# A change to a kernel

A Trainium2 kernel in raw Bass. Each change is traced through the code before it is run; then its result is given, and at the end why.

## The inputs

From the reference program:

~~~python
kernel_name = 'mk_flamingo_gated_d1_seqx_r4_1c35ac'
~~~

The reference program's inputs, by name, type and shape:

~~~text
x: float32 [32, 128, 512]
ctx_2048: float32 [32, 128, 512]
g_xattn: float32 [1]
g_ffn: float32 [1]
L0_xattn_Wq: float32 [512, 128]
L0_xattn_Wkv: float32 [1024, 128]
L0_xattn_Wout: float32 [128, 512]
L0_xattn_bout: float32 [128]
L0_ffn_w_gate: float32 [2048, 512]
L0_ffn_w_up: float32 [2048, 512]
L0_ffn_w_down: float32 [512, 2048]
~~~

## The kernel

This version passes the check below. Parts that the changes do not touch are left out, as marked.

~~~python
import concourse.bass as bass
from concourse import mybir
from contextlib import ExitStack
# ... lines 4 to 9 stand in the diff
def gated_cross_attention_and_bitlinear_ffn(
    nc, x, ctx, g_xattn, g_ffn, WqT, WkvT, WoutT, bout, w_gateT, w_upT, w_downT, hadamard, eye, y
):
    B, C, N = x.shape
    HID = WqT.shape[1]
    D = 64
    H = HID // D
    NP = H // 2
    NT = N // 128
    FF = w_gateT.shape[1]
    FC = FF // 128
    FS = FF // 512
    LN_EPS = 1e-5
    Q_EPS = 1e-5
# ... lines 24 to 26 left out
    with cm:
        def sb(name, shape, dt):
            return cm.enter_context(nc.sbuf_tensor(name, shape, dt))
        def pb(name, shape, dt):
            return cm.enter_context(nc.psum_tensor(name, shape, dt))
        def sem(name):
            return cm.enter_context(nc.semaphore(name))
        eye32 = sb("eye32", [128, 128], F32)
        eye16 = sb("eye16", [128, 128], F16)
        had16 = sb("had16", [128, 128], F16)
        ones32 = sb("ones32", [128, 128], F32)
        wqkv_hi = sb("wqkv_hi", [C, 3 * HID], F16)
# ... lines 39 to 56 stand in the diff
        a_mv = sb("a_mv", [128, 2], F32)
        a_rs = sb("a_rs", [128, 2], F32)
        xn = sb("xn", [128, N], F32)
# ... lines 60 to 73 stand in the diff
        xb = sb("xb", [128, N], F32)
        y1 = sb("y1", [128, N], F32)
        c_stat = sb("c_stat", [128, 6], F32)
        c_mv = sb("c_mv", [128, 2], F32)
# ... lines 78 to 83 left out
        th = sb("th", [128, 2, 512], F32)
        hb = sb("hb", [128, 2, FF], F32)
        hT = sb("hT", [128, 2, FF], F16)
        hq = hb[:, 0, 0:FF // 2].bitcast(F16)
        hqT = hT[:, 0, :].bitcast(BF16).rearrange("p (a t) -> p a t", a=FC)
        yo = z[:, 1, :]
        psA = pb("psA", [128, 2, 512], F32)
        psS = pb("psS", [128, 2, 512], F32)
# ... lines 92 to 117 stand in the diff
        o_free = sem("o_free")
        xb_done = sem("xb_done")
        c_chain = sem("c_chain")
        c_var, c_rstd = sem("c_var"), sem("c_rstd")
# ... lines 122 to 126 left out
        xq_scale = sem("xq_scale")
        th_done = sem("th_done")
        fly_v, fly_p = sem("fly_v"), sem("fly_p")
# ... lines 130 to 137 stand in the diff
        for h in range(H):
            O_ORDER.append(("pv", h))
            if h % 2 == 0 and h:
                O_ORDER.append(("oT", h // 2 - 1))
        O_ORDER += [("oT", NP - 1), ("out", 0)]
        O_USES = len(O_ORDER)
# ... lines 144 to 150 left out
        C_USES = len(C_ORDER)
# ... lines 152 to 155 left out
        FLY = 4
        def at(eng, s, per, n, k):
            v = n * per + k
            if isinstance(v, int):
                if v > 0:
                    eng.wait_ge(s, v)
                return
            eng.wait_ge(s, v)
        def before(u, uses):
            return (0, u - 2) if u >= 2 else (-1, max(v for v in range(uses) if v % 2 == u % 2))
        def o_use(name, i):
            return O_ORDER.index((name, i))
        def c_use(name, i):
            return C_ORDER.index((name, i))
        def c_free_count(u):
            if u == C_USES - 1:
                return y_done, 1, 1
# ... lines 173 to 231 stand in the diff
            o = hb[:, 1 - s % 2, :].rearrange("p (g two w) -> p g two w", two=2, w=w)
            return a, o
        def butterfly_waits(eng, n, s):
            if s == 0:
                at(eng, c_free_v, C_FREES_V, n, c_free_count(c_use("up", FS - 1))[2])
                at(eng, hq_done, 1, n, 0)
# ... lines 238 to 276 stand in the diff
                    heads = slice(4 * g + odd, 4 * g + odd + 3, 2)
                    own = slice(D * odd, D * odd + D)
                    for part, dst in ((2, k1[0:D, heads, :]), (3, k1[D:2 * D, heads, :]), (0, q1[0:D, heads, :]),
# ... lines 280 to 293 stand in the diff
            G = nc.gpsimd
            G.memset(minus_half[:], -0.5).then_inc(half_done, 1)
            G.memset(ln_eps[:], LN_EPS).then_inc(half_done, 1)
            pool.wait_ge(half_done, 2)
            def a_norm(n, par, _):
                at(pool, a_chain, A_CHAIN, n, 2)
                G.tensor_tensor(a_rs[:, 0:1], a_mv[:, 1:2], ln_eps[:], ALU.add).then_inc(a_var, 1)
# ... lines 301 to 307 stand in the diff
                G.tensor_tensor(c_hl[:, 1, :], ct[:], c_hl[:, 0, :], ALU.subtract).then_inc(a_lo, 1)
            def b_xb(n, par, _):
                at(pool, o_free, O_USES, n, 0)
                at(pool, x_in, 16, n, 16)
                G.tensor_tensor(xb[:], xt[:, par, :], bo[:, 1:2].to_broadcast([128, N]), ALU.add).then_inc(xb_done, 1)
            def c_norm(n, par, _):
                at(pool, c_chain, C_CHAIN, n, 2)
                G.tensor_tensor(c_rs[:, 0:1], c_mv[:, 1:2], ln_eps[:], ALU.add).then_inc(c_var, 1)
                at(pool, c_var, 1, n, 1)
                G.tensor_tensor(c_rs[:, 1:2], c_rs[:, 0:1], minus_half[:], ALU.pow).then_inc(c_rstd, 1)
                at(pool, c_chain, C_CHAIN, n, 3)
                at(pool, out_done, 16, n, 0)
                for stage in range(2):
# ... lines 321 to 325 left out
                    G.tensor_tensor(o[:, :, 0, :], a[:, :, 0, :], a[:, :, 1, :], ALU.add).then_inc(z_chain, 1)
                    G.tensor_tensor(o[:, :, 1, :], a[:, :, 0, :], a[:, :, 1, :], ALU.subtract).then_inc(z_chain, 1)
            def c_fly(n, par, s):
# ... lines 329 to 336 stand in the diff
            V.memset(ones32[:], 1.0).then_inc(ones_done, 1)
# ... lines 338 to 355 stand in the diff
            link(V.tensor_copy(wo_hi, wo_in))
# ... lines 357 to 383 stand in the diff
                at(dve, a_chain, A_CHAIN, n, 1)
                V.memset(idle[:], 0.0)
                V.bn_aggr(a_mv[:], a_stat[:]).then_inc(a_chain, 1)
                at(dve, a_rstd, 1, n, 1)
# ... lines 388 to 415 stand in the diff
                    return
                u = o_use("pv", h)
                at(dve, o_filled, O_USES, n, u + 1)
                o = psO[:, u % 2, 0:NT * (D + 1)].rearrange("p (t d) -> p t d", t=NT)
                at(dve, o_free, O_USES, n, u)
                V.reciprocal(rsum[:].unsqueeze(2), o[:, :, D:D + 1]).then_inc(o_rsum, 1)
# ... lines 422 to 424 left out
                V.tensor_tensor(O[:, :, h * D:(h + 1) * D], o[:, :, 0:D],
                                rsum[:].unsqueeze(2).to_broadcast([128, NT, D]), ALU.mult).then_inc(o_free, 1)
            def b_oT(n, par, p):
                at(dve, o_hi, NP, n, p + 1)
                V.tensor_tensor(OT[:, 1, p, :], psO[:, o_use("oT", p) % 2, :], OT[:, 0, p, :],
                                ALU.subtract).then_inc(o_free, 1)
            def b_out(n, par, _):
# ... lines 432 to 434 left out
                V.scalar_tensor_tensor(y1[:], psO[:, (O_USES - 1) % 2, :], tg[:, 0:1], xb[:], ALU.mult,
                                       ALU.add).then_inc(o_free, 1)
# ... lines 437 to 484 left out
            def c_hT(n, par, q):
                at(dve, c_hi, 1 + FS, n, 2 + q)
                fl = slice(512 * q, 512 * q + 512)
                V.tensor_tensor(hT[:, 1, fl], psC[:, c_use("hT", q) % 2, :], hT[:, 0, fl],
                                ALU.subtract).then_inc(c_free_v, 1)
            def c_had2(n, par, q):
                at(dve, c_free_a, C_FREES_A, n, c_free_count(c_use("had2", q))[2])
                V.tensor_reduce(cs[:, 8 + q:9 + q], hb[:, 1, 512 * q:512 * q + 512], AX.X, ALU.max,
                                apply_absolute_value=True).then_inc(f2_max, 1)
            def c_hq(n, par, _):
                at(dve, f2_max, FS, n, FS)
                V.tensor_reduce(cs[:, 0:1], cs[:, 8:8 + FS], AX.X, ALU.max).then_inc(c_chain, 1)
                at(dve, c_chain, C_CHAIN, n, 9)
                V.tensor_scalar(cs[:, 1:2], cs[:, 0:1], 128.0 ** -0.5, Q_EPS, ALU.mult, ALU.max).then_inc(c_chain, 1)
                at(dve, c_chain, C_CHAIN, n, 10)
                V.reciprocal(cs[:, 2:3], cs[:, 1:2]).then_inc(c_chain, 1)
                V.tensor_scalar(cs[:, 7:8], cs[:, 1:2], ws[:, 7:8], None, ALU.mult).then_inc(c_chain, 1)
                at(dve, c_chain, C_CHAIN, n, 12)
                V.tensor_scalar(cs[:, 3:4], cs[:, 2:3], 127.0, 128.0 ** -0.5, ALU.mult, ALU.mult).then_inc(c_chain, 1)
                at(dve, c_chain, C_CHAIN, n, 13)
                at(dve, c_filled, C_USES, n, 0)
                V.tensor_scalar(hq, hb[:, 1, :], cs[:, 3:4], MAGIC, ALU.mult, ALU.add).then_inc(hq_done, 1)
            def c_hqT(n, par, q):
                u = c_use("hqT", q)
                at(dve, c_filled, C_USES, n, u + 1)
                V.tensor_scalar(hqT[:, 4 * q:4 * q + 4, :].rearrange("p a t -> p (a t)"),
                                psC[:, u % 2, 0:256].bitcast(F16), MAGIC, None, ALU.subtract).then_inc(c_free_v, 1)
            def c_down(n, par, _):
                at(dve, c_filled, C_USES, n, C_USES)
# ... lines 514 to 520 stand in the diff
        def _(act):
            S = nc.scalar
# ... lines 523 to 549 stand in the diff
                at(act, o_filled, O_USES, n, 0)
                S.copy(OT[:, 0, p, :], psO[:, u % 2, :]).then_inc(o_hi, 1)
            def c_zT(n, par, _):
                at(act, c_filled, C_USES, n, c_use("zT", 0) + 1)
                S.copy(zT[:, 0, :], psC[:, c_use("zT", 0) % 2, :]).then_inc(c_hi, 1)
            def c_had(n, par, _):
# ... lines 556 to 558 left out
            def c_gu(n, par, s):
# ... lines 560 to 562 left out
                S.activation(th[:, 0, :], psC[:, g % 2, :], ACT.Tanh, scale=cs[:, 4:5]).then_inc(th_done, 1)
            def c_hT(n, par, q):
                u = c_use("hT", q)
                at(act, c_filled, C_USES, n, u + 1)
                S.copy(hT[:, 0, 512 * q:512 * q + 512], psC[:, u % 2, :]).then_inc(c_hi, 1)
            def c_had2(n, par, q):
# ... lines 569 to 575 stand in the diff
            mm = nc.tensor.matmul
            def split(out, a_hi, a_lo, b_hi, b_lo, first=True, last=True):
                mm(out, a_hi, b_hi, start=first, stop=False)
# ... lines 579 to 629 stand in the diff
            def b_s(n, par, hj):
                h, jt = hj
                use = h * NT + jt
                if jt == 0 and h % 4 == 0:
                    at(pe, heads_in[h // 4], 16 * 12, n, 16 * 12)
                    at(pe, max_in[h // 4], 16, n, 16)
                off, u = before(use, S_USES)
                at(pe, p_done, S_USES, n, off * S_USES + u + 1)
                keys = slice(128 * jt, 128 * jt + 128)
                mm(psS[:, use % 2, :], k1[:, h, keys], q1[:, h, :], start=True, stop=False)
                mm(psS[:, use % 2, :], k2[:, h, keys], q2[:, h, :], start=False, stop=True).then_inc(s_filled, 1)
            def b_pv(n, par, hi):
                h, it = hi
                use = o_use("pv", h)
# ... lines 644 to 655 stand in the diff
                use = o_use("oT", p)
                off, u = before(use, O_USES)
                at(pe, o_free, O_USES, n, max(u, o_use("pv", 2 * p + 1)) + 1)
                for it in range(NT):
                    last = nc.tensor.transpose(psO[:, use % 2, 128 * it:128 * it + 128],
                                               O[:, it, 128 * p:128 * p + 128], eye32[:])
                last.then_inc(o_filled, 1)
            def b_out(n, par, _):
                use = o_use("out", 0)
                at(pe, o_free, O_USES, n, use)
                for p in range(NP):
                    last = split(psO[:, use % 2, :], wout_hi[:, p, :], wout_lo[:, p, :], OT[:, 0, p, :],
                                 OT[:, 1, p, :], p == 0, p == NP - 1)
                last.then_inc(o_filled, 1)
            def c_bank(n, name, i):
                use = c_use(name, i)
                off, u = before(use, C_USES)
# ... lines 673 to 675 left out
            def c_zT(n, par, _):
                out = c_bank(n, "zT", 0)
                at(pe, z_chain, 4, n, 4)
                for b in range(NT):
                    last = nc.tensor.transpose(out[:, 128 * b:128 * b + 128], z[:, 0, 128 * b:128 * b + 128], eye32[:])
                last.then_inc(c_filled, 1)
# ... lines 682 to 684 left out
            def c_had(n, par, _):
                out = c_bank(n, "had", 0)
                at(pe, c_free_v, C_FREES_V, n, 1)
                for b in range(NT):
                    last = hadamard128(out[:, 128 * b:128 * b + 128], zT, 128 * b)
                last.then_inc(c_filled, 1)
            def c_xqT(n, par, _):
                out = c_bank(n, "xqT", 0)
                at(pe, c_free_a, C_FREES_A, n, 1)
                for b in range(NT):
                    last = nc.tensor.transpose(out[:, 64 * b:64 * b + 64].bitcast(F16), xq[:, 128 * b:128 * b + 128],
                                               eye16[:])
                last.then_inc(c_filled, 1)
            def c_gu(n, par, s):
                if s == 0:
# ... lines 700 to 705 stand in the diff
            def c_hT(n, par, q):
                out = c_bank(n, "hT", q)
                if q == 0:
                    at(pe, fly_v, FLY, n, FLY)
                    at(pe, fly_p, FLY, n, FLY)
                for b in range(4):
                    last = nc.tensor.transpose(out[:, 128 * b:128 * b + 128],
                                               hb[:, 0, 512 * q + 128 * b:512 * q + 128 * b + 128], eye32[:])
                last.then_inc(c_filled, 1)
            def c_had2(n, par, q):
                out = c_bank(n, "had2", q)
                at(pe, c_free_v, C_FREES_V, n, c_free_count(c_use("hT", q))[2])
                for b in range(4):
                    last = hadamard128(out[:, 128 * b:128 * b + 128], hT, 512 * q + 128 * b)
                last.then_inc(c_filled, 1)
            def c_hqT(n, par, q):
                out = c_bank(n, "hqT", q)
                at(pe, hq_done, 1, n, 1)
                for b in range(4):
                    last = nc.tensor.transpose(out[:, 64 * b:64 * b + 64].bitcast(F16),
                                               hq[:, 512 * q + 128 * b:512 * q + 128 * b + 128], eye16[:])
                last.then_inc(c_filled, 1)
# ... lines 728 to 737 stand in the diff
           L0_ffn_w_gate, L0_ffn_w_up, L0_ffn_w_down):
    import numpy as np
    import concourse.bacc as bacc
# ... lines 741 to 758 left out
~~~

## The check

Each version is built for the chip and then run in the instruction-level simulator with its race detector on. The run must end, and the outputs must be finite and agree with the reference within bounds. A version can fail by a data race, a semaphore race, a deadlock, NaN or inf, wrong values, a read of memory that it has not written, or a refusal by the build. The simulator fills memory that was never written with NaN and refuses most reads of bytes that still belong to an earlier tile.

## Change 1, to the kernel above

~~~diff
--- before.py
+++ after.py
@@ -4,6 +4,7 @@
 F32 = mybir.dt.float32
 F16 = mybir.dt.float16
 BF16 = mybir.dt.bfloat16
+F8 = mybir.dt.float8e4
 ALU = mybir.AluOpType
 ACT = mybir.ActivationFunctionType
 AX = mybir.AxisListType
@@ -39,18 +40,20 @@
         wqkv_lo = sb("wqkv_lo", [C, 3 * HID], F16)
         wout_hi = sb("wout_hi", [128, NP, C], F16)
         wout_lo = sb("wout_lo", [128, NP, C], F16)
-        wg_t = sb("wg_t", [128, NT, FF], BF16)
-        wu_t = sb("wu_t", [128, NT, FF], BF16)
-        wd_t = sb("wd_t", [128, FC, N], BF16)
+        wg_t = sb("wg_t", [128, NT, FF], F8)
+        wu_t = sb("wu_t", [128, NT, FF], F8)
+        wd_t = sb("wd_t", [128, FC, N], F8)
         gates = sb("gates", [128, 2], F32)
         tg = sb("tg", [128, 2], F32)
         bo = sb("bo", [128, 2], F32)
         ws = sb("ws", [128, 16], F32)
+        w_abs_sum = sb("w_abs_sum", [128, 4], F32)
         minus_half = sb("minus_half", [128, 1], F32)
         ln_eps = sb("ln_eps", [128, 1], F32)
         idle = sb("idle", [128, 1], F32)
         shift = sb("shift", [128, 1], F32)
         magic = sb("magic", [128, 1], F32)
+        w_seen = sb("w_seen", [128, 1], F32)
         xt = sb("xt", [128, 2, N], F32)
         ct = sb("ct", [128, N], F32)
         a_stat = sb("a_stat", [128, 6], F32)
@@ -60,14 +63,16 @@
         x_hl = sb("x_hl", [128, 2, N], F16)
         c_hl = sb("c_hl", [128, 2, N], F16)
         qk = sb("qk", [128, 4, NP, N], F16)
-        vt = sb("vt", [128, 2, NT, H, D + 1], F32)
+        v_hi = sb("v_hi", [128, 2, NT, H, D + 1], F16)
+        v_lo = sb("v_lo", [128, 2, NT, H, D], F16)
         neg_max = sb("neg_max", [128, H, NT], F16)
         max_row = sb("max_row", [4 * NT, 2, 128], F16)
         k1 = sb("k1", [128, H, N], F16)
         q1 = sb("q1", [128, H, N], F16)
         k2 = sb("k2", [D + 1, H, N], F16)
         q2 = sb("q2", [D + 1, H, N], F16)
-        P = sb("P", [128, 2, NT, N], F32)
+        P = sb("P", [128, 2, 2 * N], F32)
+        P_hl = sb("P_hl", [128, 2, 2, NT, N], F16)
         rsum = sb("rsum", [128, NT], F32)
         O = sb("O", [128, NT, HID], F32)
         OT = sb("OT", [128, 2, NP, N], F16)
@@ -92,26 +97,24 @@
         psO = pb("psO", [128, 2, 512], F32)
         psC = pb("psC", [128, 2, 512], F32)
         consts_in, attn_w_in = sem("consts_in"), sem("attn_w_in")
-        ffn_w_in = [sem("ffn_w_in_0"), sem("ffn_w_in_1")]
         had_copied = sem("had_copied")
         attn_w_split = sem("attn_w_split")
-        ternary_done = sem("ternary_done")
+        raw_in = [sem("raw_in_0"), sem("raw_in_1"), sem("raw_in_2")]
+        raw_free, abs_done, ternary_done = sem("raw_free"), sem("abs_done"), sem("ternary_done")
         w_chain = sem("w_chain")
         w_rowsum, w_sum = sem("w_rowsum"), sem("w_sum")
-        ones_done, tanh_done, w_ready, half_done = sem("ones_done"), sem("tanh_done"), sem("w_ready"), sem("half_done")
+        ones_done, tb_done, tanh_done, w_ready, half_done = sem("ones_done"), sem("tb_done"), sem("tanh_done"), sem("w_ready"), sem("half_done")
         x_in, ctx_in, out_done = sem("x_in"), sem("ctx_in"), sem("out_done")
         a_chain = sem("a_chain")
         a_var, a_rstd = sem("a_var"), sem("a_rstd")
         a_hi, a_lo = sem("a_hi"), sem("a_lo")
         a_filled = sem("a_filled")
         a_split_hi = sem("a_split_hi")
-        a_split = sem("a_split")
-        a_vcopy = sem("a_vcopy")
-        a_max_done = sem("a_max_done")
-        max_row_done = sem("max_row_done")
+        a_free = sem("a_free")
         heads_in, max_in = [sem("heads_in_0"), sem("heads_in_1")], [sem("max_in_0"), sem("max_in_1")]
         s_filled = sem("s_filled")
         p_done = sem("p_done")
+        p_hi, p_lo = sem("p_hi"), sem("p_lo")
         o_filled = sem("o_filled")
         o_rsum = sem("o_rsum")
         o_hi = sem("o_hi")
@@ -130,8 +133,16 @@
         f2_max = sem("f2_max")
         hq_scale, hq_done = sem("hq_scale"), sem("hq_done")
         y_done = sem("y_done")
-        sync_passed = sem("sync_passed")
-        A_USES = 3 * NT + H * NT + 2
+        passed, pe_passed = sem("passed"), sem("pe_passed")
+        A_ORDER = [("q", 0), ("k", 0)]
+        for p in range(NP):
+            between = {1: [("v", p)], 3: [("q", p + 1)], 5: [("k", p + 1)]} if p < NP - 1 else {1: [("v", p)]}
+            for i in range(2 * NT):
+                A_ORDER += [("max", 2 * NT * p + i)] + between.get(i, [])
+            if p == NP // 2:
+                A_ORDER.insert(len(A_ORDER) - 7, ("row", 0))
+        A_ORDER += [("row", 1)]
+        A_USES = len(A_ORDER)
         S_USES = H * NT
         HALF = H * NT // 2
         O_ORDER = []
@@ -173,59 +184,70 @@
             mine = C_ORDER[u][0] in SCALAR_FREES
             count = sum((name in SCALAR_FREES) == mine for name, _ in C_ORDER[:u + 1])
             return (c_free_a, C_FREES_A, count) if mine else (c_free_v, C_FREES_V, count)
-        def max_use(i):
-            return 3 * NT + i + (1 if i >= HALF + SM_LEAD else 0)
+        def a_use(name, i):
+            return A_ORDER.index((name, i))
+        LAST_PROJECTION = max(u for u, (name, _) in enumerate(A_ORDER) if name in "qkv")
         def max_head(i):
             return 2 * (i // (2 * NT)) + i % 2
         def max_tile(i):
             return i // 2 % NT
-        SM_LEAD = 2
-        ROW_USE = [3 * NT + HALF + SM_LEAD, A_USES - 1]
+        LOADS = [(m, piece) for m in range(3) for piece in (0, 1, 2, 3, 0)]
+        W_STEPS = [("w_load", 0), ("w_load", 1), ("w_load", 2)]
+        for m in range(3):
+            i = 5 * m
+            W_STEPS += [("w_abs", i), ("w_load", i + 3), ("w_abs", i + 1), ("w_abs", i + 2), ("w_abs", i + 3),
+                        ("w_scale", m)]
+            for j in range(1, 5):
+                W_STEPS += [("w_round", i + j)] + ([("w_load", i + j + 3)] if i + j + 3 < len(LOADS) else [])
+        W_STEPS.append(("w_ready", 0))
         TICKS = H * NT
+        PV_LAG = 6
         PLAN = [[] for _ in range(TICKS)]
         for k in range(TICKS):
             PLAN[k].append((0, "b_s", (k // NT, k % NT)))
-            if k >= NT:
-                h = k // NT - 1
-                PLAN[k].append((0, "b_pv", (h, k % NT)))
-                if k % NT == NT - 1 and h % 2 == 0 and h:
-                    PLAN[k].append((0, "b_oT", h // 2 - 1))
-            else:
-                PLAN[k].append((-1, "b_pv", (H - 1, k)))
-        PLAN[3].append((-1, "b_oT", NP - 1))
-        PLAN[6].append((0, "b_xb", 0))
-        PLAN[0].append((1, "a_load", 0))
+            j = (k - PV_LAG) % TICKS
+            offset = 0 if k >= PV_LAG else -1
+            PLAN[k].append((offset, "b_pv", (j // NT, j % NT)))
+            if j % NT == NT - 1 and j // NT % 2 == 0 and j // NT:
+                PLAN[k].append((offset, "b_oT", j // NT // 2 - 1))
+        PLAN[PV_LAG - 1].append((-1, "b_oT", NP - 1))
+        PLAN[PV_LAG].insert(1, (-1, "b_out", 0))
+        PLAN[4].append((0, "b_xb", 0))
+        PLAN[0].append((0, "a_heads", 1))
         PLAN[1].append((0, "a_maxrow", 1))
-        PLAN[2].append((1, "a_norm", 0))
-        PLAN[4][1:1] = [(1, "a_proj", 0), (1, "a_proj", 1), (-1, "b_out", 0)]
-        for i in range(2, 3 * NT):
-            PLAN[5 + (i - 2) * 7 // (3 * NT - 2)].append((1, "a_proj", i))
-        for i in range(H * NT):
-            PLAN[12 + i * 20 // (H * NT)].append((1, "a_max", i))
-            if i == HALF + SM_LEAD - 1:
-                PLAN[12 + i * 20 // (H * NT)].append((1, "a_maxrow", 0))
-        PLAN[23].append((1, "a_heads", 0))
-        PLAN[31].append((1, "a_heads", 1))
-        for k, name, i in ([(7, "c_norm", 0), (9, "c_zT", 0), (10, "c_had", 0), (12, "c_xqT", 0)]
-                           + [(13 + s, "c_gu", s) for s in range(FS)]
-                           + [(17 + s, "c_fly", s) for s in range(FLY)]
-                           + [(21, "c_hT", 0), (22, "c_hT", 1), (22, "c_had2", 0), (23, "c_hT", 2),
-                              (23, "c_had2", 1), (24, "c_hT", 3), (24, "c_had2", 2), (25, "c_had2", 3), (26, "c_hq", 0)]
-                           + [(28 + q // 2, "c_hqT", q) for q in range(FS)] + [(30, "c_down", 0)]):
-            PLAN[k].append((-1, name, i))
+        PLAN[8].append((2, "a_load", 0))
+        for i, (name, j) in enumerate(A_ORDER[:-1]):
+            step = {"max": "a_max", "row": "a_maxrow"}.get(name, "a_proj")
+            PLAN[2 + i * (TICKS - 2) // (A_USES - 1)].append((1, step, (name, j) if step == "a_proj" else j))
+        PLAN[17].append((1, "a_heads", 0))
+        PLAN[30].append((2, "a_norm", 0))
+        C_START = PV_LAG + 2
+        for k, name, i in ([(0, "c_norm", 0), (2, "c_zT", 0), (3, "c_had", 0), (5, "c_xqT", 0)]
+                           + [(6 + s, "c_gu", s) for s in range(FS)]
+                           + [(10 + s, "c_fly", s) for s in range(FLY)]
+                           + [(15, "c_hT", 0), (16, "c_hT", 1), (17, "c_had2", 0), (18, "c_hT", 2),
+                              (19, "c_had2", 1), (20, "c_hT", 3), (21, "c_had2", 2), (22, "c_had2", 3), (23, "c_hq", 0)]
+                           + [(25 + q, "c_hqT", q) for q in range(FS)] + [(29, "c_down", 0)]):
+            k += C_START
+            PLAN[k % TICKS].insert(len(PLAN[k % TICKS]), (-1 - k // TICKS, name, i))
         def run(eng, steps_of):
-            def iteration(t, parity, elements=None):
-                for tick in PLAN:
+            def iteration(t, parity, check):
+                for k, tick in enumerate(PLAN):
                     for offset, name, i in tick:
-                        if name in steps_of and (elements is None or 0 <= t + offset < B):
+                        if name in steps_of and (not check or 0 <= t + offset < B):
                             steps_of[name](t + offset, (parity + offset) % 2, i)
-            for t in (-1, 0, 1):
-                iteration(t, t % 2, B)
-            with eng.Fori(2, B - 2, 2) as t:
-                iteration(t, 0)
-                iteration(t + 1, 1)
-            for t in range(B - 2, B + 1):
-                iteration(t, t % 2, B)
+                    if check and t in (-1, 0):
+                        part = (t + 1) * TICKS + k
+                        for name, i in W_STEPS[part * len(W_STEPS) // (2 * TICKS):(part + 1) * len(W_STEPS) // (2 * TICKS)]:
+                            if name in steps_of:
+                                steps_of[name](i)
+            for t in range(-2, 4):
+                iteration(t, t % 2, True)
+            with eng.Fori(4, B - 3, 2) as t:
+                iteration(t, 0, False)
+                iteration(t + 1, 1, False)
+            for t in range(B - 2, B + 2):
+                iteration(t, t % 2, True)
         def butterfly(s):
             w = 128 << s
             a = hb[:, s % 2, :].rearrange("p (g two w) -> p g two w", two=2, w=w)
@@ -238,39 +260,51 @@
             else:
                 at(eng, fly_v, FLY, n, s)
                 at(eng, fly_p, FLY, n, s)
+        def projected(u):
+            return sum(name in "qkv" for name, _ in A_ORDER[:u + 1])
+        def halves_of(tile, par):
+            name, i = tile
+            if name == "v":
+                return v_hi[:, par, i, :, 0:D], v_lo[:, par, i, :, :]
+            part = 0 if name == "q" else 2
+            return qk[:, part, i, :], qk[:, part + 1, i, :]
+        def shaped_as(dst, bank):
+            return bank if len(dst.shape) == 2 else bank.rearrange("p (h d) -> p h d", h=H)
         block = cm.enter_context(nc.Block())
-        raw = [P[:, :, :, :].rearrange("p a b c -> p (a b c)"), hb[:, :, :].rearrange("p a b -> p (a b)")]
-        RAW = 2 * FF
+        attn_raw = P[:, :, :].rearrange("p a b -> p (a b)")
+        raw = [hb[:, 0, :], hb[:, 1, :], hT[:, :, :].rearrange("p a f -> p (a f)").bitcast(F32)]
+        raw_abs = P_hl[:, 0, 0, :, :].rearrange("p t i -> p (t i)")
+        w_below = th[:, :, :].rearrange("p a f -> p (a f)").bitcast(BF16)
         TERNARY = [(w_gateT, wg_t), (w_upT, wu_t), (w_downT, wd_t)]
+        def piece_of(w, m, piece):
+            kk = FF // TERNARY[m][1].shape[2]
+            return w[:, piece * kk:(piece + 1) * kk, :]
         @block.sync
         def _(sp):
-            for dst, src in ((eye32[:], eye), (hb[:, 0, 0:128], hadamard),
+            for dst, src in ((eye32[:], eye), (th[:, 0, 0:128], hadamard),
                              (gates[:, 0:1], g_xattn.unsqueeze(0).to_broadcast([128, 1])),
                              (gates[:, 1:2], g_ffn.unsqueeze(0).to_broadcast([128, 1])),
                              (bo[:, 0:1], bout.unsqueeze(1))):
                 sp.dma_start(dst, src).then_inc(consts_in, 16)
-            sp.dma_start(raw[0][:, 0:HID], WqT).then_inc(attn_w_in, 16)
-            sp.dma_start(raw[0][:, HID:3 * HID], WkvT).then_inc(attn_w_in, 16)
-            sp.dma_start(raw[0][:, 3 * HID:3 * HID + NP * C].rearrange("p (a c) -> p a c", a=NP),
+            sp.dma_start(attn_raw[:, 0:HID], WqT).then_inc(attn_w_in, 16)
+            sp.dma_start(attn_raw[:, HID:3 * HID], WkvT).then_inc(attn_w_in, 16)
+            sp.dma_start(attn_raw[:, 3 * HID:3 * HID + NP * C].rearrange("p (a c) -> p a c", a=NP),
                          WoutT.rearrange("(a p) c -> p a c", p=128)).then_inc(attn_w_in, 16)
-            for m, (w, t) in enumerate(TERNARY):
-                if m == 0:
-                    sp.wait_ge(attn_w_split, 1)
-                    sp.wait_ge(had_copied, 1)
-                else:
-                    sp.wait_ge(ternary_done, m)
-                kk = RAW // t.shape[2]
-                wv = w.rearrange("(a p) f -> p a f", p=128)
-                for piece in range(2):
-                    sp.dma_start(raw[piece].rearrange("p (a f) -> p a f", a=kk),
-                                 wv[:, piece * kk:(piece + 1) * kk, :]).then_inc(ffn_w_in[piece], 16)
+            def w_load(i):
+                m, piece = LOADS[i]
+                w, t = TERNARY[m]
+                if i >= 3:
+                    sp.wait_ge(raw_free, i - 2)
+                sp.dma_start(raw[i % 3].rearrange("p (a f) -> p a f", f=t.shape[2]),
+                             piece_of(w.rearrange("(a p) f -> p a f", p=128), m, piece)).then_inc(raw_in[i % 3], 16)
             def a_load(n, par, _):
                 at(sp, xb_done, 1, n, -1)
                 sp.dma_start(xt[:, par, :], x[n]).then_inc(x_in, 16)
                 at(sp, a_lo, 2, n, 0)
                 sp.dma_start(ct[:], ctx[n]).then_inc(ctx_in, 16)
             def a_heads(n, par, g):
-                at(sp, a_split, 2 * NT, n, 2 * NT)
+                at(sp, a_free, A_USES, n, a_use("k", 2 * g + 1) + 1)
+                sp.sem_inc(passed, 1)
                 at(sp, s_filled, S_USES, n, (g + 1) * HALF - S_USES)
                 pairs = slice(g * NP // 2, (g + 1) * NP // 2)
                 for odd in range(2):
@@ -280,14 +314,14 @@
                                       (0, q1[D:2 * D, heads, :]), (2, k2[0:D, heads, :]), (1, q2[0:D, heads, :])):
                         sp.dma_start(dst, qk[own, part, pairs, :]).then_inc(heads_in[g], 16)
             def a_maxrow(n, par, g):
-                at(sp, max_row_done, 2, n, g + 1)
-                sp.sem_inc(sync_passed, 1)
+                at(sp, a_free, A_USES, n, a_use("row", g) + 1)
+                sp.sem_inc(passed, 1)
                 at(sp, s_filled, S_USES, n, (g + 1) * HALF - S_USES)
                 sp.dma_start(q2[D:D + 1, 4 * g:4 * g + 4, :], max_row[:, g, :]).then_inc(max_in[g], 16)
             def c_down(n, par, _):
                 at(sp, y_done, 1, n, 1)
                 sp.dma_start(y[n], yo).then_inc(out_done, 16)
-            run(sp, dict(a_load=a_load, a_heads=a_heads, a_maxrow=a_maxrow, c_down=c_down))
+            run(sp, dict(w_load=w_load, a_load=a_load, a_heads=a_heads, a_maxrow=a_maxrow, c_down=c_down))
             sp.wait_ge(out_done, 16 * B)
         @block.gpsimd
         def _(pool):
@@ -301,7 +335,7 @@
                 at(pool, a_var, 1, n, 1)
                 at(pool, a_hi, 3, n, 0)
                 G.tensor_tensor(a_rs[:, 1:2], a_rs[:, 0:1], minus_half[:], ALU.pow).then_inc(a_rstd, 1)
-                at(pool, a_filled, A_USES, n, 3 * NT - A_USES)
+                at(pool, a_filled, A_USES, n, LAST_PROJECTION + 1 - A_USES)
                 at(pool, a_hi, 3, n, 2)
                 G.tensor_tensor(x_hl[:, 1, :], xn[:], x_hl[:, 0, :], ALU.subtract).then_inc(a_lo, 1)
                 at(pool, a_hi, 3, n, 3)
@@ -329,8 +363,19 @@
                 butterfly_waits(pool, n, s)
                 a, o = butterfly(s)
                 G.tensor_tensor(o[:, :, 1, :], a[:, :, 0, :], a[:, :, 1, :], ALU.subtract).then_inc(fly_p, 1)
-            pool.wait_ge(w_ready, 1)
-            run(pool, dict(a_norm=a_norm, b_xb=b_xb, c_norm=c_norm, c_fly=c_fly))
+            def b_s(n, par, hj):
+                h, jt = hj
+                if jt % 2 == 0:
+                    return
+                c = (h * NT + jt) // 2
+                off, last = (0, h - 2) if h >= 2 else (-1, H + h - 2)
+                at(pool, o_filled, O_USES, n, off * O_USES + o_use("pv", last) + 1)
+                at(pool, p_hi, S_USES // 2, n, c + 1)
+                part = slice(jt - 1, jt + 1)
+                G.tensor_tensor(P_hl[:, h % 2, 1, part, :], P[:, c % 2, :].rearrange("p (t i) -> p t i", t=2),
+                                P_hl[:, h % 2, 0, part, :], ALU.subtract).then_inc(p_lo, 1)
+            pool.wait_ge(tb_done, 1)
+            run(pool, dict(b_s=b_s, a_norm=a_norm, b_xb=b_xb, c_norm=c_norm, c_fly=c_fly))
         @block.vector
         def _(dve):
             V = nc.vector
@@ -338,18 +383,18 @@
             V.memset(shift[:], EXP_SHIFT).then_inc(ones_done, 1)
             V.memset(magic[:], MAGIC).then_inc(ones_done, 1)
             V.memset(k2[D:D + 1, :, :], 1.0).then_inc(ones_done, 1)
-            V.memset(vt[:, :, :, :, D:D + 1].rearrange("p a t h o -> p (a t h) o"), 1.0).then_inc(ones_done, 1)
+            V.memset(v_hi[:, :, :, :, D:D + 1].rearrange("p a t h o -> p (a t h) o"), 1.0).then_inc(ones_done, 1)
             dve.wait_ge(consts_in, 16 * 5)
             V.tensor_copy(eye16[:], eye32[:]).then_inc(ones_done, 1)
-            V.tensor_copy(had16[:], hb[:, 0, 0:128]).then_inc(had_copied, 1)
+            V.tensor_copy(had16[:], th[:, 0, 0:128]).then_inc(had_copied, 1)
             links = [0]
             def link(ins):
                 links[0] += 1
                 ins.then_inc(w_chain, 1)
                 dve.wait_ge(w_chain, links[0])
             dve.wait_ge(attn_w_in, 16 * 3)
-            w_in = raw[0][:, 0:3 * HID]
-            wo_in = raw[0][:, 3 * HID:3 * HID + NP * C]
+            w_in = attn_raw[:, 0:3 * HID]
+            wo_in = attn_raw[:, 3 * HID:3 * HID + NP * C]
             wo_hi = wout_hi[:, :, :].rearrange("p a c -> p (a c)")
             wo_lo = wout_lo[:, :, :].rearrange("p a c -> p (a c)")
             link(V.tensor_copy(wqkv_hi[:], w_in))
@@ -357,27 +402,28 @@
             link(V.tensor_tensor(wqkv_lo[:], w_in, wqkv_hi[:], ALU.subtract))
             V.tensor_tensor(wo_lo, wo_in, wo_hi, ALU.subtract).then_inc(attn_w_split, 1)
             dve.wait_ge(tanh_done, 1)
-            link(V.tensor_tensor(bo[:, 1:2], bo[:, 0:1], tg[:, 0:1], ALU.mult))
-            below = k1[:, :, :].rearrange("p a f -> p (a f)").bitcast(BF16)
-            for m, (w, t) in enumerate(TERNARY):
-                kk = RAW // t.shape[2]
-                for piece in range(2):
-                    dve.wait_ge(ffn_w_in[piece], 16 * (m + 1))
-                    link(V.tensor_reduce(ws[:, 8 + piece:9 + piece], raw[piece], AX.X, ALU.add,
-                                         apply_absolute_value=True))
-                V.tensor_tensor(ws[:, 10:11], ws[:, 8:9], ws[:, 9:10], ALU.add).then_inc(w_rowsum, 1)
+            V.tensor_tensor(bo[:, 1:2], bo[:, 0:1], tg[:, 0:1], ALU.mult).then_inc(tb_done, 1)
+            dve.wait_ge(tb_done, 1)
+            dve.wait_ge(had_copied, 1)
+            def w_scale(m):
+                dve.wait_ge(abs_done, 4 * (m + 1))
+                V.tensor_reduce(ws[:, 12:13], w_abs_sum[:], AX.X, ALU.add).then_inc(w_rowsum, 1)
                 dve.wait_ge(w_sum, m + 1)
-                link(V.tensor_scalar(ws[:, m:m + 1], psO[:, 0, 0:1], 1.0 / (N * FF), Q_EPS, ALU.mult, ALU.max))
-                link(V.reciprocal(ws[:, 4 + m:5 + m], ws[:, m:m + 1]))
-                for piece in range(2):
-                    above = t[:, piece * kk:(piece + 1) * kk, :].rearrange("p a f -> p (a f)")
-                    link(V.tensor_scalar(above, raw[piece], ws[:, 4 + m:5 + m], 0.5, ALU.mult, ALU.is_gt))
-                    link(V.tensor_scalar(below, raw[piece], ws[:, 4 + m:5 + m], -0.5, ALU.mult, ALU.is_lt))
-                    link(V.tensor_tensor(above, above, below, ALU.subtract))
-                V.tensor_copy(ws[:, 11:12], ws[:, m:m + 1]).then_inc(ternary_done, 1)
-            link(V.tensor_scalar(ws[:, 4:7], ws[:, 0:3], 1.0 / 127.0, None, ALU.mult))
-            V.tensor_tensor(ws[:, 7:8], ws[:, 6:7], tg[:, 1:2], ALU.mult).then_inc(w_ready, 1)
-            dve.wait_ge(w_ready, 1)
+                link(V.tensor_scalar(ws[:, m:m + 1], psC[:, 0, 0:1], 1.0 / (N * FF), Q_EPS, ALU.mult, ALU.max))
+                link(V.tensor_scalar(ws[:, 4 + m:5 + m], ws[:, m:m + 1], 0.5, None, ALU.mult))
+                link(V.tensor_scalar(ws[:, 8 + m:9 + m], ws[:, m:m + 1], -0.5, None, ALU.mult))
+            def w_round(i):
+                m, piece = LOADS[i]
+                t = piece_of(TERNARY[m][1], m, piece).rearrange("p a f -> p (a f)")
+                dve.wait_ge(raw_in[i % 3], 16 * (i // 3 + 1))
+                link(V.tensor_scalar(w_below, raw[i % 3], ws[:, 8 + m:9 + m], None, ALU.is_lt))
+                V.scalar_tensor_tensor(t, raw[i % 3], ws[:, 4 + m:5 + m], w_below, ALU.is_gt,
+                                       ALU.subtract, saturate=False).then_inc(raw_free, 1)
+                dve.wait_ge(raw_free, i + 1)
+            def w_finish(_):
+                link(V.tensor_scalar(ws[:, 4:7], ws[:, 0:3], 1.0 / 127.0, None, ALU.mult))
+                V.tensor_tensor(ws[:, 7:8], ws[:, 6:7], tg[:, 1:2], ALU.mult).then_inc(w_ready, 1)
+                dve.wait_ge(w_ready, 1)
             def a_norm(n, par, _):
                 at(dve, x_in, 16, n, 16)
                 V.bn_stats(a_stat[:], xt[:, par, :]).then_inc(a_chain, 1)
@@ -388,28 +434,27 @@
                 V.tensor_scalar(xn[:], xt[:, par, :], a_mv[:, 0:1], a_rs[:, 1:2], ALU.subtract,
                                 ALU.mult).then_inc(a_hi, 1)
                 at(dve, a_hi, 3, n, 1)
-                at(dve, a_filled, A_USES, n, 3 * NT - A_USES)
+                at(dve, a_filled, A_USES, n, LAST_PROJECTION + 1 - A_USES)
                 V.tensor_copy(x_hl[:, 0, :], xn[:]).then_inc(a_hi, 1)
                 at(dve, ctx_in, 16, n, 16)
                 V.tensor_copy(c_hl[:, 0, :], ct[:]).then_inc(a_hi, 1)
-            def a_proj(n, par, i):
-                if i < 2 * NT:
-                    lo, p = (1, i) if i < NT else (3, i - NT)
-                    at(dve, a_split_hi, 2 * NT, n, i + 1)
-                    V.tensor_tensor(qk[:, lo, p, :], psA[:, i % 2, :], qk[:, lo - 1, p, :],
-                                    ALU.subtract).then_inc(a_split, 1)
+            def a_proj(n, par, tile):
+                u = A_ORDER.index(tile)
+                at(dve, a_split_hi, 3 * NT, n, projected(u))
+                hi, lo = halves_of(tile, par)
+                V.tensor_tensor(lo, shaped_as(lo, psA[:, u % 2, :]), hi, ALU.subtract).then_inc(a_free, 1)
             def a_max(n, par, i):
-                h, it, u = max_head(i), max_tile(i), max_use(i)
+                h, it, u = max_head(i), max_tile(i), a_use("max", i)
                 if i % HALF == 0:
-                    at(dve, a_filled, A_USES, n, ROW_USE[i // HALF] + 1 - A_USES)
+                    at(dve, a_filled, A_USES, n, a_use("row", i // HALF) + 1 - A_USES)
                 at(dve, a_filled, A_USES, n, u + 1)
                 V.tensor_reduce(neg_max[:, h, it:it + 1], psA[:, u % 2, :], AX.X, ALU.max,
-                                negate=True).then_inc(a_max_done, 1)
+                                negate=True).then_inc(a_free, 1)
             def a_maxrow(n, par, g):
-                u = ROW_USE[g]
+                u = a_use("row", g)
                 at(dve, a_filled, A_USES, n, u + 1)
                 at(dve, max_in[g], 16, n, 0)
-                V.tensor_copy(max_row[:, g, :], psA[0:4 * NT, u % 2, 0:64].bitcast(F16)).then_inc(max_row_done, 1)
+                V.tensor_copy(max_row[:, g, :], psA[0:4 * NT, u % 2, 0:64].bitcast(F16)).then_inc(a_free, 1)
             def b_pv(n, par, hi):
                 h, it = hi
                 if it != NT - 1:
@@ -514,7 +559,7 @@
                 at(dve, out_done, 16, n, 0)
                 V.scalar_tensor_tensor(yo, psC[:, (C_USES - 1) % 2, :], cs[:, 7:8], y1[:], ALU.mult,
                                        ALU.add).then_inc(y_done, 1)
-            run(dve, dict(a_norm=a_norm, a_proj=a_proj, a_max=a_max, a_maxrow=a_maxrow, b_pv=b_pv, b_oT=b_oT,
+            run(dve, dict(w_scale=w_scale, w_round=w_round, w_ready=w_finish, a_norm=a_norm, a_proj=a_proj, a_max=a_max, a_maxrow=a_maxrow, b_pv=b_pv, b_oT=b_oT,
                           b_out=b_out, c_norm=c_norm, c_zT=c_zT, c_had=c_had, c_xqT=c_xqT, c_gu=c_gu, c_fly=c_fly,
                           c_hT=c_hT, c_had2=c_had2, c_hq=c_hq, c_hqT=c_hqT, c_down=c_down))
         @block.scalar
@@ -523,27 +568,43 @@
             act.wait_ge(consts_in, 16 * 5)
             S.activation(tg[:], gates[:], ACT.Tanh).then_inc(tanh_done, 1)
             act.wait_ge(ones_done, 6)
-            def a_proj(n, par, i):
-                at(act, a_filled, A_USES, n, i + 1)
-                if i < 2 * NT:
-                    hi, p = (0, i) if i < NT else (2, i - NT)
-                    if i == 0:
-                        at(act, heads_in[0], 16 * 12, n, 0)
-                        at(act, heads_in[1], 16 * 12, n, 0)
-                        at(act, a_filled, A_USES, n, 0)
-                    S.copy(qk[:, hi, p, :], psA[:, i % 2, :]).then_inc(a_split_hi, 1)
-                else:
+            def w_abs(i):
+                m, piece = LOADS[i]
+                act.wait_ge(raw_in[i % 3], 16 * (i // 3 + 1))
+                if piece == 0:
+                    act.wait_ge(had_copied, 1)
+                    if m:
+                        act.wait_ge(w_rowsum, m)
+                S.activation(raw_abs[:], raw[i % 3], ACT.Abs, accum_out=w_abs_sum[:, piece:piece + 1]).then_inc(abs_done, 1)
+                act.wait_ge(abs_done, 4 * m + piece + 1)
+                if piece == 0:
+                    S.copy(w_seen[:], w_abs_sum[:, 0:1]).then_inc(raw_free, 1)
+            def a_proj(n, par, tile):
+                u = A_ORDER.index(tile)
+                at(act, a_filled, A_USES, n, u + 1)
+                name, i = tile
+                if name == "q":
+                    if i % 2 == 0:
+                        at(act, heads_in[i // 2], 16 * 12, n, 0)
+                elif name == "v" and i == 0:
                     at(act, o_filled, O_USES, n, o_use("pv", H - 1) + 1 - 2 * O_USES)
-                    S.copy(vt[:, par, i - 2 * NT, :, 0:D],
-                           psA[:, i % 2, :].rearrange("p (h d) -> p h d", h=H)).then_inc(a_vcopy, 1)
+                hi, _ = halves_of(tile, par)
+                S.copy(hi, shaped_as(hi, psA[:, u % 2, :])).then_inc(a_split_hi, 1)
             def b_s(n, par, hj):
                 h, jt = hj
                 u = h * NT + jt
+                c = u // 2
                 at(act, s_filled, S_USES, n, u + 1)
-                if jt == 0:
+                if jt % 2 == 0:
+                    at(act, p_lo, S_USES // 2, n, c - 1)
+                S.activation(P[:, c % 2, (jt % 2) * N:(jt % 2 + 1) * N], psS[:, u % 2, :], ACT.Exp,
+                             bias=shift[:]).then_inc(p_done, 1)
+                if jt % 2:
                     off, last = (0, h - 2) if h >= 2 else (-1, H + h - 2)
                     at(act, o_filled, O_USES, n, off * O_USES + o_use("pv", last) + 1)
-                S.activation(P[:, h % 2, jt, :], psS[:, u % 2, :], ACT.Exp, bias=shift[:]).then_inc(p_done, 1)
+                    at(act, p_done, S_USES, n, u + 1)
+                    S.copy(P_hl[:, h % 2, 0, jt - 1:jt + 1, :],
+                           P[:, c % 2, :].rearrange("p (t i) -> p t i", t=2)).then_inc(p_hi, 1)
             def b_oT(n, par, p):
                 u = o_use("oT", p)
                 at(act, o_filled, O_USES, n, u + 1)
@@ -569,7 +630,8 @@
                 u = c_use("had2", q)
                 at(act, c_filled, C_USES, n, u + 1)
                 S.copy(hb[:, 1, 512 * q:512 * q + 512], psC[:, u % 2, :]).then_inc(c_free_a, 1)
-            run(act, dict(a_proj=a_proj, b_s=b_s, b_oT=b_oT, c_zT=c_zT, c_had=c_had, c_gu=c_gu, c_hT=c_hT,
+            act.wait_ge(attn_w_split, 1)
+            run(act, dict(w_abs=w_abs, a_proj=a_proj, b_s=b_s, b_oT=b_oT, c_zT=c_zT, c_had=c_had, c_gu=c_gu, c_hT=c_hT,
                           c_had2=c_had2))
         @block.tensor
         def _(pe):
@@ -579,51 +641,44 @@
                 mm(out, a_lo, b_hi, start=False, stop=False)
                 return mm(out, a_hi, b_lo, start=False, stop=last)
             pe.wait_ge(ones_done, 6)
-            for m in range(len(TERNARY)):
+            pe.wait_ge(attn_w_split, 1)
+            def w_scale(m):
                 pe.wait_ge(w_rowsum, m + 1)
-                mm(psO[:, 0, 0:1], ones32[:], ws[:, 10:11], start=True, stop=True).then_inc(w_sum, 1)
-            pe.wait_ge(w_ready, 1)
-            def a_proj(n, par, i):
-                off, u = before(i, A_USES)
-                if i < 2:
-                    if u == ROW_USE[1]:
-                        at(pe, max_row_done, 2, n, 0)
-                    else:
-                        at(pe, a_max_done, H * NT, n, 0)
-                elif u < 2 * NT:
-                    at(pe, a_split, 2 * NT, n, u + 1)
-                else:
-                    at(pe, a_vcopy, NT, n, u - 2 * NT + 1)
-                out = psA[:, i % 2, :]
-                if i == 0:
+                mm(psC[:, 0, 0:1], ones32[:], ws[:, 12:13], start=True, stop=True).then_inc(w_sum, 1)
+            def w_finish(_):
+                pe.wait_ge(w_ready, 1)
+            def a_bank(n, use):
+                off, u = before(use, A_USES)
+                at(pe, a_free, A_USES, n, off * A_USES + u + 1)
+                return psA[:, use % 2, :]
+            def a_proj(n, par, tile):
+                use = A_ORDER.index(tile)
+                out = a_bank(n, use)
+                if use == 0:
                     at(pe, a_hi, 3, n, 3)
                     at(pe, a_lo, 2, n, 2)
-                if i < 2 * NT:
-                    cols = slice(128 * i, 128 * i + 128)
-                    s = x_hl if i < NT else c_hl
-                    split(out, wqkv_hi[:, cols], wqkv_lo[:, cols], s[:, 0, :], s[:, 1, :]).then_inc(a_filled, 1)
+                name, i = tile
+                cols = slice(128 * i, 128 * i + 128)
+                if name == "v":
+                    v = slice(2 * HID, 3 * HID)
+                    last = split(out, c_hl[:, 0, cols], c_hl[:, 1, cols], wqkv_hi[:, v], wqkv_lo[:, v])
                 else:
-                    keys = slice(128 * (i - 2 * NT), 128 * (i - 2 * NT) + 128)
-                    v = slice(2 * HID, 3 * HID)
-                    split(out, c_hl[:, 0, keys], c_hl[:, 1, keys], wqkv_hi[:, v], wqkv_lo[:, v]).then_inc(a_filled, 1)
+                    w = slice(cols.start + HID * (name == "k"), cols.stop + HID * (name == "k"))
+                    of = x_hl if name == "q" else c_hl
+                    last = split(out, wqkv_hi[:, w], wqkv_lo[:, w], of[:, 0, :], of[:, 1, :])
+                last.then_inc(a_filled, 1)
             def a_max(n, par, i):
-                h, it, use = max_head(i), max_tile(i), max_use(i)
-                off, u = before(use, A_USES)
-                if u < 3 * NT:
-                    at(pe, a_vcopy, NT, n, u - 2 * NT + 1)
-                elif u == ROW_USE[0]:
-                    at(pe, max_row_done, 2, n, 1)
-                else:
-                    at(pe, a_max_done, H * NT, n, [max_use(j) for j in range(H * NT)].index(u) + 1)
-                if i == 0:
-                    at(pe, a_split, 2 * NT, n, 2 * NT)
+                h, it, use = max_head(i), max_tile(i), a_use("max", i)
+                out = a_bank(n, use)
+                if i % (2 * NT) == 0:
+                    at(pe, a_split_hi, 3 * NT, n, projected(a_use("k", h // 2)))
                 rows = slice(D * (h % 2), D * (h % 2) + D)
-                mm(psA[:, use % 2, :], qk[rows, 0, h // 2, 128 * it:128 * it + 128], qk[rows, 2, h // 2, :],
+                mm(out, qk[rows, 0, h // 2, 128 * it:128 * it + 128], qk[rows, 2, h // 2, :],
                    start=True, stop=True).then_inc(a_filled, 1)
             def a_maxrow(n, par, g):
-                use = ROW_USE[g]
-                done = [j for j in range(H * NT) if max_use(j) < use and (max_use(j) % 2 == use % 2 or j < (g + 1) * HALF)]
-                at(pe, a_max_done, H * NT, n, max(done) + 1)
+                use = a_use("row", g)
+                a_bank(n, use)
+                at(pe, a_free, A_USES, n, a_use("max", (g + 1) * HALF - 1) + 1)
                 nc.tensor.transpose(psA[0:4 * NT, use % 2, 0:64].bitcast(F16),
                                     neg_max[:, 4 * g:4 * g + 4, :].rearrange("p h t -> p (h t)"),
                                     eye16[:]).then_inc(a_filled, 1)
@@ -644,12 +699,14 @@
                 if it == 0:
                     off, u = before(use, O_USES)
                     at(pe, o_free, O_USES, n, off * O_USES + u + 1)
-                    at(pe, p_done, S_USES, n, (h + 1) * NT)
-                    at(pe, a_vcopy, NT, n, NT)
+                    at(pe, p_lo, S_USES // 2, n, (h + 1) * NT // 2)
+                    at(pe, a_free, A_USES, n, a_use("v", NT - 1) + 1)
                 out = psO[:, use % 2, it * (D + 1):(it + 1) * (D + 1)]
                 for jt in range(NT):
-                    last = mm(out, P[:, h % 2, jt, 128 * it:128 * it + 128], vt[:, par, jt, h, :],
-                              start=jt == 0, stop=jt == NT - 1)
+                    hi, lo = (P_hl[:, h % 2, half, jt, 128 * it:128 * it + 128] for half in range(2))
+                    mm(out, hi, v_hi[:, par, jt, h, :], start=jt == 0, stop=False)
+                    mm(out[:, 0:D], hi, v_lo[:, par, jt, h, :], start=False, stop=False)
+                    last = mm(out, lo, v_hi[:, par, jt, h, :], start=False, stop=jt == NT - 1)
                 if it == NT - 1:
                     last.then_inc(o_filled, 1)
             def b_oT(n, par, p):
@@ -700,6 +757,7 @@
                     at(pe, c_free_v, C_FREES_V, n, c_free_count(c_use("xqT", 0))[2])
                 for name, w in (("gate", wg_t), ("up", wu_t)):
                     out = c_bank(n, name, s)
+                    pe.sem_inc(pe_passed, 1)
                     for b in range(NT):
                         last = mm(out, xqT[:, b, :], w[:, b, 512 * s:512 * s + 512], start=b == 0, stop=b == NT - 1)
                     last.then_inc(c_filled, 1)
@@ -728,10 +786,11 @@
             def c_down(n, par, _):
                 out = c_bank(n, "down", 0)
                 at(pe, c_free_v, C_FREES_V, n, c_free_count(c_use("hqT", FS - 1))[2])
+                pe.sem_inc(pe_passed, 1)
                 for c in range(FC):
                     last = mm(out, hqT[:, c, :], wd_t[:, c, :], start=c == 0, stop=c == FC - 1)
                 last.then_inc(c_filled, 1)
-            run(pe, dict(a_proj=a_proj, a_max=a_max, a_maxrow=a_maxrow, b_s=b_s, b_pv=b_pv, b_oT=b_oT, b_out=b_out,
+            run(pe, dict(w_scale=w_scale, w_ready=w_finish, a_proj=a_proj, a_max=a_max, a_maxrow=a_maxrow, b_s=b_s, b_pv=b_pv, b_oT=b_oT, b_out=b_out,
                          c_zT=c_zT, c_had=c_had, c_xqT=c_xqT, c_gu=c_gu, c_hT=c_hT, c_had2=c_had2, c_hqT=c_hqT,
                          c_down=c_down))
 def kernel(x, ctx_2048, g_xattn, g_ffn, L0_xattn_Wq, L0_xattn_Wkv, L0_xattn_Wout, L0_xattn_bout,
~~~

### Trace

1. The diff, in order.
 - Adds `F8`, and `wg_t`, `wu_t` and `wd_t` become fp8. Adds `w_abs_sum` and `w_seen`.
 - `vt` becomes `v_hi`/`v_lo`. `P` becomes a [128, 2, 2N] fp32 staging buffer, and `P_hl` holds fp16 halves.
 - New semaphores: `raw_in[3]`, `raw_free`, `abs_done`, `tb_done`, `a_free`, `p_hi`, `p_lo`, `passed`, `pe_passed`.
 - `A_ORDER` replaces the fixed psA order. `LOADS`/`W_STEPS` interleave weight preparation with iterations -1 and 0.
 - `PLAN` is re-timed, with `PV_LAG = 6`, `C_START = 8` and a prologue from -2 to 3.
 - `raw` moves onto hb[0], hb[1] and hT. `raw_abs` lies on P_hl, `w_below` on th, `attn_raw` on P.
 - SP gets `w_load`, Pool `b_s`, DVE `w_scale`/`w_round`/`w_finish`, ACT `w_abs` and a two-part `b_s`. PE gets `w_scale`, `a_bank` and a three-matmul `b_pv`.

2. Sizes. H = 8, NT = 4, NP = 4, FF = 2048, FS = 4 and TICKS = 32. `attn_raw` needs 3*512 + 4*128 = 2048 fp32, and P holds 2*1024, so it fits. `raw_abs` is NT*N = 2048 fp16 elements, matching one raw piece. hT is 2*2048 fp16, or 2048 fp32, and th bitcast to BF16 gives 2048 elements.

3. Is `P` overwritten before the attention weights are split? ACT does `act.wait_ge(attn_w_split, 1)` before `run`, and PE waits for it too. The first `b_s` exponentials come at t = 0. This closes.

4. psA: `a_bank` waits `a_free` for the previous use of the same parity, and DVE increments `a_free` once per use, in `a_proj`, `a_max` and `a_maxrow`, in `A_ORDER`. For use 2 the wait is a_free >= 1. For use 0 of n = 0, `before` gives off = -1 and u = 44, so the value is -46 + 45 < 0 and is skipped. The count has 12 + 32 + 2 = 46 uses. Closed.

5. b_pv: `P_hl` hi is written by ACT, lo by Pool. PE waits p_lo >= (h+1)*2, and Pool's lo comes after `p_hi`. The first matmul of each `it` carries start=True over the bank. Per the Trainium skill's PSUM page, that clears bits, not data, so the earlier finished columns keep their values. The ones column gets hi*1 and lo*1, while v_lo covers only D columns. Values are sound.

6. The weight schedule. LOADS has 15 entries. W_STEPS has 3 + 14 + 14 + 11 + 1 = 43 entries, and step s lies in the first part p with (p+1)*43 >= (s+1)*64. For m = 0: w_abs 0 is step 3, loads and abs follow, w_scale is 8, w_round 1..4 are steps 9, 11, 13, 15, and w_load 7 is step 16. For m = 1: w_abs 5 is step 17. For m = 2: w_abs 10, 11, 12, 13 are steps 31, 33, 34, 35.

7. Who increments `raw_free`? Two engines do. ACT: `S.copy(w_seen[:], ...).then_inc(raw_free, 1)` when piece == 0, for i = 0, 5, 10. DVE: `w_round` for 1..4, 6..9, 11..14. SP reads it as an ordered count: `sp.wait_ge(raw_free, i - 2)`. Load 7 needs raw_free >= 5 and writes raw[1], the slot that load 4 occupied. The intended five are abs0 and rounds 1, 2, 3, 4.

8. Can abs5 be counted before round 4? `w_abs(5)` waits raw_in[2] >= 32, that is loads 2 and 5. Load 5 waits raw_free >= 3, met by abs0, round 1 and round 2. It also waits had_copied and w_rowsum >= 1, which DVE issued before round 1. None names round 4.

9. Could the interleaved steps order it anyway? Round 4 is step 15, p = 23, t = -1. w_abs 5 is step 17, p = 26. Up to there ACT's last projection is ("k", 3), use 33 at tick 2 + 33*30//45 = 24. It waits a_filled >= 34. PE filled use 33 after a_free >= 32, that is DVE's uses 0..31, and use 31 sits at tick 22. Round 4 follows use 32 at tick 23 on DVE. ("v", 3) is use 38 at tick 27, after w_abs 5. So round 3 (p = 20) is ordered, and round 4 is not. `b_s` of n = -1 is skipped at t = -1, so no other wait joins them.

10. Hence raw_free >= 5 can be met by abs0, rounds 1 to 3 and abs5, with round 4 still reading raw[1]. The times make it plausible: after use 31, ACT has one copy, one 2048-element Abs and a small copy. DVE has a max reduction and two 2048-element passes. SP would then start load 7 under the reader. The same shape recurs with abs10 and round 9.

11. `raw_abs` over P_hl[:, 0, 0]. w_abs 11 is step 33, p = 50, tick 18 of t = 0. ACT wrote head 4's hi part for jt 0..1 at tick 17, and Pool reads it after p_hi. At tick 18 ACT waits p_lo >= 8 only, chunk index 7, whereas Pool's read is chunk 8. Nothing orders it against the Abs write.

12. Then w_abs 12 at tick 20 overwrites all of head 4's hi half, and `b_pv` for head 4 starts at tick 22. Also w_abs 10 (tick 15) lands while PE still has tiles 2 and 3 of head 2 to do at ticks 16 and 17. This is a data race on every schedule, with wrong values behind it, though it comes one iteration later than step 10.

13. Remaining aliases. th, psC and hb are first used by the C stage for n = 0 at t = 1 (tick 8 on), after w_ready in program order on DVE. PE has `pe.wait_ge(w_ready, 1)` too. These close.

14. Weighing. Two faults stand. The shared counter `raw_free`, incremented from ACT and DVE without an order between abs5 and round 4, is met in iteration -1. The overwrite of P_hl by `raw_abs` is certain but comes in iteration 0. The forecast is that the run fails, first as a semaphore race on `raw_free`, with a data race on `P_hl` as the runner-up.

Verdict before the run: it fails with a semaphore race (chance of passing: 4 in 100).

### Result

The version failed with a semaphore race.

~~~text
SemaphoreRace: SP (I-94) waits for semaphore $107 raw_free >= 5, which can be met by DVE (I-1478) (incremented it to 5) and also by Activation (I-4104) (incremented it to 6): on hardware the wait may pass after either.
~~~

## Trying a fix

Steps 7 to 10 found it: SP's `raw_free >= 5` is load 7, DVE's increment to 5 is round 4, Activation's to 6 is `w_abs(5)`. `w_abs` must wait for `5 * m` frees. The `P_hl` alias of steps 11 and 12 is moved to `th`.

~~~diff
--- before.py
+++ after.py
@@ -274,5 +274,5 @@
         attn_raw = P[:, :, :].rearrange("p a b -> p (a b)")
         raw = [hb[:, 0, :], hb[:, 1, :], hT[:, :, :].rearrange("p a f -> p (a f)").bitcast(F32)]
-        raw_abs = P_hl[:, 0, 0, :, :].rearrange("p t i -> p (t i)")
+        raw_abs = th[:, :, :].rearrange("p a f -> p (a f)").bitcast(F16)
         w_below = th[:, :, :].rearrange("p a f -> p (a f)").bitcast(BF16)
         TERNARY = [(w_gateT, wg_t), (w_upT, wu_t), (w_downT, wd_t)]
@@ -576,4 +576,5 @@
                     if m:
                         act.wait_ge(w_rowsum, m)
+                        act.wait_ge(raw_free, 5 * m)
                 S.activation(raw_abs[:], raw[i % 3], ACT.Abs, accum_out=w_abs_sum[:, piece:piece + 1]).then_inc(abs_done, 1)
                 act.wait_ge(abs_done, 4 * m + piece + 1)
~~~

The wait places `w_abs(5)` after round 4 and `w_abs(10)` after round 9, so every count of `raw_free` has one meaning; all awaited steps stand earlier in `W_STEPS`, so no cycle appears. It also ends DVE's reads of `w_below` before Activation writes the same `th` bytes, and `abs_done` orders the way back. Both views fill exactly 4096 bytes. The main risk is a hidden fault in the large re-timing or the fp8 weights. Chance of passing: 82 in 100.

The patched version passed the check.

The run confirms the two edits together in the simulator; the patched version was not run on a chip. The patch cures the race: load 7 cannot pass before round 4. It gives up any overlap of `w_abs(5)` with round 4. "must wait" is too strong for the reported race, since separate counts for the two engines would also cure that. With `raw_abs` on `th`, though, `w_abs(5)` still has to stay behind round 4, which reads `w_below` in the same bytes. For `w_abs(10)` the wait was not needed as order. The move to `th` was not tested alone.

## Why change 1 failed

The rule comes from the message: a wait that either of two unordered increments can meet may pass after either. Before the change the loads of the second and third matrices waited for `ternary_done`, which DVE alone raised, so its counts came in one engine's order. A chip could be harmed: by the code, load 7's DMA may overwrite `raw[1]` while DVE still reads it, giving wrong ternary weights (not run).

The trace in hindsight. Steps 7 to 9 and the first part of step 10 decided it. One clause of step 10 is false: "The same shape recurs with abs10 and round 9." Round 9 runs on DVE at tick 12 of t = 0. DVE frees psA use 17 at tick 13, PE needs that before use 19 at tick 14, and ACT's `b_s` at tick 15 waits on a later PE matmul before `w_abs(10)`. That pair is ordered. The second fault, `raw_abs` over live `P_hl` (steps 11 and 12), stands by the code but no run showed it alone; the patched version moves `raw_abs` to `th`. Step 13 leans partly on left-out C-stage lines.

To carry over. When more than one engine increments a semaphore and a wait reads its value as a position in a combined order, check for each threshold that every increment the wait does not count is ordered after the wait or after the increments that it counts.
